# A change to a kernel

A Trainium2 kernel in raw Bass. Each change is traced through the code before it is run; then its result is given, and at the end why.

## The inputs

From the reference program:

~~~python
kernel_name = 'mk_audio_tower_d1_tok_audfeat512_r4_d3d364'
~~~

The reference program's inputs, by name, type and shape:

~~~text
x: float32 [8, 375, 128]
L0_tok_w_compress: float32 [64, 128, 1]
L0_tok_b_compress: float32 [64]
L0_tok_w_main: float32 [64, 64, 3]
L0_tok_b_main: float32 [64]
L0_tok_w_expand: float32 [128, 64, 1]
L0_tok_b_expand: float32 [128]
L0_tok_g_conv_norm: float32 [128]
L0_tok_b_conv_norm: float32 [128]
L0_tok_w_ff1: float32 [64, 128]
L0_tok_b_ff1: float32 [64]
L0_tok_w_ff2: float32 [128, 64]
L0_tok_b_ff2: float32 [128]
L0_tok_g_ff_norm: float32 [128]
L0_tok_b_ff_norm: float32 [128]
L0_attn_Wq: float32 [128, 128]
L0_attn_bq: float32 [128]
L0_attn_Wk: float32 [128, 128]
L0_attn_bk: float32 [128]
L0_ffn_gw1: float32 [128, 64]
L0_ffn_gb1: float32 [64]
L0_ffn_gw2: float32 [64, 8]
L0_ffn_gb2: float32 [8]
L0_ffn_we1: float32 [8, 128, 256]
L0_ffn_be1: float32 [8, 256]
L0_ffn_we2: float32 [8, 256, 128]
L0_ffn_be2: float32 [8, 128]
~~~

## The kernel

This version passes the check below. Parts that the changes do not touch are left out, as marked.

~~~python
from contextlib import ExitStack
import concourse.bass as bass
from concourse import mybir
B, T, D = 8, 375, 128
BN = 64
TP = T - 2
E, H = 8, 256
NJ = 3
P = T // NJ
ROWS = [len(range(j, TP, NJ)) for j in range(NJ)]
OFF = [sum(ROWS[:j]) for j in range(NJ)]
TE = TP + 1
HC = H // 128
NC = E * HC
KC = 72
EPS = 1e-5
SCALE = float(D) ** -0.5
LAG = {"a1": 0, "a2": 0, "a3": 0, "a3b": 0,
       "a4": 1, "a5": 1, "a6": 1, "a6b": 1,
       "s3a": 2, "s3b": 2, "b1": 2, "b2": 2,
       "sc": 3, "pt": 3, "at": 3, "atb": 3,
       "h1": 4, "g1": 4, "g2": 4, "g3": 4, "g4": 4,
       "moe": 5, "out": 6}
ORDER = [0, "s3a", "h1", 1, "g1", "out", 2, "a4", "a1", 3, "s3b", "g2", 4, "a5", "sc", 5, "a2", 6, "a6", 7,
         "pt", "b1", 8, "a6b", 9, "at", 10, "g3", "b2", 11, "a3", 12, "atb", 13, "g4", 14, "a3b", 15, "flush"]
STEPS = B + 6
def pieces(t):
    for name in ORDER:
        lag = LAG["moe" if name == "flush" or isinstance(name, int) else name]
        if 0 <= t - lag < B:
            yield name, t - lag
def audio_tower(nc, x, xt, wc, bc, wm, bm, we, be, g1, b1, wf1, bf1, wf2, bf2, g2, b2, wq, bq, wk, bk,
                gw1, gb1, gw2, gb2, we1, be1, we2, be2, out):
    fp32, fp32r, u32 = mybir.dt.float32, mybir.dt.float32r, mybir.dt.uint32
    ALU, ACT, AX = mybir.AluOpType, mybir.ActivationFunctionType, mybir.AxisListType
    with ExitStack() as ctx:
        def sb(name, shape, dt=fp32):
            return ctx.enter_context(nc.sbuf_tensor(name, shape, dt))
        def sem(name):
            return ctx.enter_context(nc.semaphore(name))
# ... lines 41 to 51 left out
        bias64 = sb("bias64", [BN, 8])
# ... lines 53 to 55 left out
        w1_sb = sb("w1_sb", [D, E, H])
        w1hi = sb("w1hi", [D, E, H], fp32r)
        w1lo = sb("w1lo", [D, E, H], fp32r)
# ... lines 59 to 66 left out
        th1, z1 = sb("th1", [BN, T]), sb("z1", [BN, T])
# ... lines 68 to 70 left out
        r1 = sb("r1", [P, NJ, D])
# ... lines 72 to 74 left out
        y_t = sb("y_t", [D, T])
        f1 = sb("f1", [BN, T])
# ... lines 77 to 85 left out
        xn_t = sb("xn_t", [D, TP])
        q_t = sb("q_t", [D, TE])
        k_t = sb("k_t", [D, TP])
        nmax = sb("nmax", [P, NJ])
        prob = sb("prob", [P, NJ, TP])
        psum_row = sb("psum_row", [P, NJ])
        rinv = sb("rinv", [P, NJ])
        prob_t = sb("prob_t", [P, NJ, TE])
        h2 = sb("h2", [P, B, NJ * D])
# ... lines 95 to 98 left out
        gh_t = sb("gh_t", [BN, TE])
# ... lines 100 to 117 left out
        c_t = sb("c_t", [KC, B, TE], fp32r)
        g_sb = [sb(f"g_sb{i}", [128, TP]) for i in range(2)]
        gs_sb = [sb(f"gs_sb{i}", [128, TP]) for i in range(4)]
        yo = sb("yo", [D, TE])
        ob = sb("ob", [P, NJ * D])
# ... lines 123 to 126 left out
        def bank(name):
            return ctx.enter_context(nc.psum_tensor(name, [128, 512], fp32))
        F = [bank(f"F{i}") for i in range(3)]
        PH = [bank(f"PH{i}") for i in range(2)]
        CB = [bank(f"CB{i}") for i in range(2)]
        PY = bank("PY")
# ... lines 133 to 136 left out
        S = {n: sem("s_" + n) for n in names}
# ... lines 138 to 141 left out
        s_rstd = [sem(f"s_rstd{i}") for i in range(4)]
        def wait(eng, name, value):
            if value > 0:
                eng.wait_ge(S[name], value)
        block = ctx.enter_context(nc.Block())
        @block.sync
        def _(sp):
            sp.dma_start(wc_sb[:], wc).then_inc(S["wearly"], 16)
            sp.dma_start(wm_sb[:], wm).then_inc(S["wearly"], 16)
            sp.dma_start(we_sb[:], we).then_inc(S["wearly"], 16)
            for b in range(B):
                sp.dma_start(xt_sb[:, b, :], xt[:, b, :]).then_inc(s_xt[b], 16)
                sp.dma_start(x_sb[:, b, :], x[b].rearrange("(p j) d -> p (j d)", j=NJ)).then_inc(s_x[b], 16)
            sp.dma_start(w1_sb[:], we1.rearrange("e d h -> d e h")).then_inc(S["wlate"], 16)
            sp.dma_start(w2_sb[:], we2.rearrange("e (c p) d -> p (e c) d", p=128)).then_inc(S["wlate"], 16)
            for t in range(STEPS + 1):
                for name, n in pieces(t):
                    if name == "a6b":
                        wait(sp, "y2", n + 1)
                        sp.dma_start(y2next[0:P - 1, :, :], y2[1:P, 0:2, :]).then_inc(S["shift"], 16)
                    if name == "out":
                        wait(sp, "ob", n + 1)
                        sp.dma_start(out[n, 0:TP - 1, :].rearrange("(p j) d -> p (j d)", j=NJ),
                                     ob[0:P - 1, :]).then_inc(S["out"], 16)
                        sp.dma_start(out[n, TP - 1:TP, :], ob[P - 1:P, 0:D]).then_inc(S["out"], 16)
            sp.wait_ge(S["out"], 32 * B)
        def pool_piece(pool, name, n):
            ln = {"a3": 0, "a6": 1, "s3a": 2, "at": 3}.get(name)
            if ln is not None:
                pool.wait_ge(s_ve[ln], n + 1)
                pool.tensor_tensor(rstd[ln][:], ve[ln][:], mhalf[:], ALU.pow).then_inc(s_rstd[ln], 1)
            if name == "a3b":
                wait(pool, "y", n + 1)
                pool.tensor_tensor(yb[:], y[:], rows[:, 3:4, :].broadcast_to([P, NJ, D]), ALU.add)\
                    .then_inc(S["yb"], 1)
        @block.gpsimd
        def _(pool):
            pool.memset(ident[:], 0.0).then_inc(S["ident"], 1)
            pool.memset(sel32[:], 0.0).then_inc(S["ident"], 1)
            pool.wait_ge(S["ident"], 2)
            pool.affine_select(out=ident[:], in_=ident[:], compare_op=ALU.not_equal, fill=1.0, base=0,
                               pattern=[[-1, 128]], channel_multiplier=1).then_inc(S["ident"], 1)
            for i, r in enumerate((0, 32)):
                pool.wait_ge(S["ident"], 3 + i)
                v = sel32[r:r + E, :, :]
                pool.affine_select(out=v, in_=v, compare_op=ALU.not_equal, fill=1.0, base=0,
                                   pattern=[[-1, E], [0, D]], channel_multiplier=1).then_inc(S["ident"], 1)
            pool.wait_ge(S["ident"], 5)
            pool.iota(iota_e[:], [[0, NJ], [1, E]], base=0, channel_multiplier=0,
                      allow_small_or_imprecise_dtypes=True).then_inc(S["init"], 1)
            pool.memset(mhalf[:], -0.5).then_inc(S["init"], 1)
            for v in (hc1[:, 0:1], hc1[:, T + 1:T + 2], q_t[:, TP:TE], prob_t[:, :, TP:TE], gh_t[:, TP:TE],
                      yo[:, TP:TE], y2next[:], c3[:], be2_sb[:]):
                pool.memset(v, 0.0).then_inc(S["init"], 1)
            for v in (xhi[:, :, TP:TE], xlo[:, :, TP:TE], c_t[:, :, TP:TE]):
                pool.memset(v.bitcast(fp32), 0.0).then_inc(S["init"], 1)
            pool.wait_ge(S["rows"], 16 * 6)
            for b in range(B):
                pool.wait_ge(s_x[b], 16)
                v = x_sb[:, b, :].rearrange("p (j d) -> p j d", j=NJ)
                pool.tensor_tensor(v, v, rows[:, 0:1, :].broadcast_to([P, NJ, D]), ALU.add).then_inc(S["xb"], 1)
                if b == 0:
                    first = list(pieces(0))
                    for name, n in first:
                        pool_piece(pool, name, n)
            pool.wait_ge(S["wsplit"], 1)
            pool.tensor_tensor(w1lo[:], w1_sb[:], w1hi[:].bitcast(fp32), ALU.subtract).then_inc(S["wsplit"], 1)
            for t in range(1, STEPS + 1):
                for name, n in pieces(t):
                    pool_piece(pool, name, n)
        @block.scalar
        def _(act):
            for i, b in enumerate((bc, bm, bf1, gb1)):
                act.dma_start(bias64[:, i:i + 1], b).then_inc(S["wearly"], 16)
            for i, b in enumerate((be, g1, b1, bf2, g2, b2)):
                act.dma_start(rows[:, i, :], b.broadcast_to([P, D])).then_inc(S["rows"], 16)
            for dst, src in ((wf1_sb[:], wf1), (wf2_sb[:], wf2), (wq_sb[:], wq), (wk_sb[:], wk), (gw1_sb[:], gw1),
# ... lines 219 to 226 left out
            act.wait_ge(S["wearly"], 16 * 7)
            act.activation(bias64[:, 4:6], bias64[:, 0:2], ACT.Copy, scale=0.5).then_inc(S["act"], 1)
            act.wait_ge(S["act"], 1)
            for t in range(STEPS + 1):
                for name, n in pieces(t):
                    if name == "a1":
                        wait(act, "a1", n + 1)
                        wait(act, "hc1", n)
                        act.activation(th1[:], F[0][0:BN, 0:T], ACT.Tanh, bias=bias64[:, 4:5], scale=0.5)
                        act.activation(z1[:], F[0][0:BN, 0:T], ACT.Identity, bias=bias64[:, 4:5], scale=0.5)\
                            .then_inc(S["z1"], 1)
                    if name == "a2":
                        wait(act, "a2", n + 1)
                        wait(act, "hc2", n)
                        act.activation(th2[:], F[0][0:BN, 0:T], ACT.Tanh, bias=bias64[:, 5:6], scale=0.5)
                        act.activation(z2[:], F[0][0:BN, 0:T], ACT.Identity, bias=bias64[:, 5:6], scale=0.5)\
                            .then_inc(S["z2"], 1)
                    if name == "a4":
                        wait(act, "a4", n + 1)
                        if n == 0:
                            act.wait_ge(S["wmid"], 16 * 12)
                        act.activation(y_t[:], F[2][:, 0:T], ACT.Copy).then_inc(S["yt"], 1)
                    if name == "a5":
                        wait(act, "a5", n + 1)
                        act.activation(f1[:], F[2][0:BN, 0:T], ACT.Gelu, bias=bias64[:, 2:3]).then_inc(S["f1"], 1)
                    if name == "s3a" and n == 0:
                        act.wait_ge(S["wlate"], 16 * 5)
                        act.activation(w1hi[:], w1_sb[:], ACT.Copy).then_inc(S["wsplit"], 1)
                    if name == "b1":
                        wait(act, "xn3", n + 1)
                        act.activation(xn3v[:, n, :], xn3[:].rearrange("p j d -> p (j d)"), ACT.Copy)\
                            .then_inc(S["xnv"], 1)
                        wait(act, "b1", n + 1)
                        act.activation(xn_t[:], F[2][:, 0:TP], ACT.Copy).then_inc(S["xnt"], 1)
                    if name == "b2":
                        wait(act, "kp", n + 1)
                        act.activation(k_t[:], F[2][:, 0:TP], ACT.Identity, bias=bias128[:, 1:2])\
                            .then_inc(S["k"], 1)
                    if name == "sc":
                        for j in range(NJ):
                            wait(act, "nmax", NJ * n + j + 1)
                            act.activation(prob[:, j, :], F[j][0:P, 0:TP], ACT.Exp, bias=nmax[:, j:j + 1],
                                           accum_out=psum_row[:, j:j + 1]).then_inc(S["prob"], 1)
                    if name == "g2":
                        wait(act, "le", n + 1)
                        act.activation(ge[:], le[:], ACT.Exp).then_inc(S["ge"], 1)
                    if name == "pt":
                        for c in (0, 2):
                            wait(act, "pt", NJ * n + c + 1)
                            act.activation(prob_t[0:ROWS[c], c, 0:TP], F[c][0:ROWS[c], 0:TP], ACT.Copy)\
                                .then_inc(S["pta"], 1)
                    if name == "h1":
                        wait(act, "h1", n + 1)
                        wait(act, "xs", n)
                        act.activation(x32[:], F[0][:, 0:TP], ACT.Copy).then_inc(S["x32"], 1)
                    if name == "g1":
                        wait(act, "g1", n + 1)
                        act.activation(gh_t[:, 0:TP], F[1][0:BN, 0:TP], ACT.Relu, bias=bias64[:, 3:4])\
                            .then_inc(S["gh"], 1)
                    if name == "g3":
                        wait(act, "dd", n + 1)
                        act.activation(th3[:], dd[:], ACT.Tanh, scale=0.5).then_inc(S["th3"], 1)
                    if name == "g4":
                        wait(act, "g4", n + 1)
                        act.activation(c_t[:, n, 0:TP], F[1][0:KC, 0:TP], ACT.Copy).then_inc(S["ct"], 1)
                    if isinstance(name, int):
                        k = name
                        wait(act, "l1", NC * n + k + 1)
                        wait(act, "gs", NC * n + k - 1)
                        act.activation(g_sb[k % 2][:], PH[k % 2][:, 0:TP], ACT.Gelu, bias=bias128[:, 2 + k:3 + k])\
                            .then_inc(S["gl"], 1)
                    if name == "flush":
                        wait(act, "l2", NC * (n + 1))
                        wait(act, "ot", n)
                        act.activation(yo[:, 0:TP], PY[:, 0:TP], ACT.Copy).then_inc(S["yo"], 1)
        @block.vector
        def _(dve):
            chain = [0]
            def link(ins):
                chain[0] += 1
                ins.then_inc(S["dve"], 1)
                dve.wait_ge(S["dve"], chain[0])
            def bc(ap):
                return ap.broadcast_to([P, NJ, E])
            def ln_stats(i, src):
                for j in range(NJ):
                    last = dve.bn_stats(stat[i][:, j, :], src[j])
                link(last)
                for j in range(NJ):
                    last = dve.bn_aggr(mv[i][:, j, :], stat[i][:, j, :])
                link(last)
                dve.tensor_scalar(ve[i][:], mv[i][:, :, 1], EPS, None, ALU.add).then_inc(s_ve[i], 1)
            def ln_apply(i, n, src, dst):
                dve.wait_ge(s_rstd[i], n + 1)
                for j in range(NJ):
                    last = dve.tensor_scalar(dst[j], src[j], mv[i][:, j, 0:1], rstd[i][:, j:j + 1],
                                             ALU.subtract, ALU.mult)
                return last
            def tiles(ap):
                return [ap[:, j, :] for j in range(NJ)]
            def flat_tiles(ap, n):
                return [ap[:, n, j * D:(j + 1) * D] for j in range(NJ)]
            def row(i):
                return rows[:, i:i + 1, :].broadcast_to([P, NJ, D])
            dve.wait_ge(S["ident"], 5)
            dve.tensor_copy(sel[:], sel32[:]).then_inc(S["init2"], 1)
            dve.wait_ge(S["wlate"], 16 * 5)
            link(dve.tensor_copy(be2hi[:], be2_sb[:]))
            link(dve.tensor_tensor(be2_sb[64:KC, :], be2_sb[64:KC, :], be2hi[64:KC, :].bitcast(fp32), ALU.subtract))
            dve.tensor_copy(be2hi[64:KC, :], be2_sb[64:KC, :]).then_inc(S["init2"], 1)
            for t in range(STEPS + 1):
                for name, n in pieces(t):
                    if name == "a1":
                        wait(dve, "z1", n + 1)
                        if n == 0:
                            dve.wait_ge(S["init"], 14)
                        dve.scalar_tensor_tensor(hc1[:, 1:T + 1], th1[:], 1.0, z1[:], ALU.add, ALU.mult)\
                            .then_inc(S["hc1"], 1)
                    if name == "a2":
                        wait(dve, "z2", n + 1)
                        dve.scalar_tensor_tensor(hc2[:], th2[:], 1.0, z2[:], ALU.add, ALU.mult)\
                            .then_inc(S["hc2"], 1)
                    if name == "a3":
                        wait(dve, "a3", n + 1)
                        wait(dve, "xb", n + 1)
                        link(dve.tensor_tensor(r1[:].rearrange("p j d -> p (j d)"), F[0][0:P, 0:NJ * D],
                                               x_sb[:, n, :], ALU.add))
                        ln_stats(0, tiles(r1))
                    if name == "a3b":
                        link(ln_apply(0, n, tiles(r1), tiles(n1)))
                        link(dve.tensor_tensor(n1[:], n1[:], row(1), ALU.mult))
                        wait(dve, "a4", n)
                        wait(dve, "yb", n)
                        dve.tensor_tensor(y[:], n1[:], row(2), ALU.add).then_inc(S["y"], 1)
                    if name == "a6":
                        wait(dve, "a6", n + 1)
                        wait(dve, "yb", n + 1)
                        link(dve.tensor_tensor(r2[:].rearrange("p j d -> p (j d)"), F[1][0:P, 0:NJ * D],
                                               yb[:].rearrange("p j d -> p (j d)"), ALU.add))
                        ln_stats(1, tiles(r2))
                    if name == "a6b":
                        link(ln_apply(1, n, tiles(r2), tiles(n2)))
                        link(dve.tensor_tensor(n2[:], n2[:], row(4), ALU.mult))
                        dve.tensor_tensor(y2[:], n2[:], row(5), ALU.add).then_inc(S["y2"], 1)
                    if name == "s3a":
                        wait(dve, "y2", n + 1)
# ... lines 373 to 380 left out
                    if name == "s3b":
                        wait(dve, "b1", n)
                        wait(dve, "xnv", n)
                        ln_apply(2, n, flat_tiles(h, n), tiles(xn3)).then_inc(S["xn3"], 1)
                    if name == "b2":
                        wait(dve, "qp", n + 1)
                        dve.tensor_scalar(q_t[:, 0:TP], F[1][:, 0:TP], bias128[:, 0:1], SCALE, ALU.add, ALU.mult)\
                            .then_inc(S["q"], 1)
                    if name == "sc":
                        for j in range(NJ):
                            wait(dve, "sc", NJ * n + j + 1)
                            dve.tensor_reduce(nmax[:, j:j + 1], F[j][0:P, 0:TP], AX.X, ALU.max, negate=True)\
                                .then_inc(S["nmax"], 1)
                    if name == "pt":
                        wait(dve, "pt", NJ * n + 2)
                        dve.tensor_copy(prob_t[0:ROWS[1], 1, 0:TP], F[1][0:ROWS[1], 0:TP]).then_inc(S["ptd"], 1)
                    if name == "at":
                        wait(dve, "prob", NJ * (n + 1))
                        link(dve.reciprocal(rinv[:], psum_row[:]))
                        wait(dve, "at", n + 1)
                        for j in range(NJ):
                            last = dve.scalar_tensor_tensor(flat_tiles(h2, n)[j], F[0][0:P, j * D:(j + 1) * D],
                                                            rinv[:, j:j + 1], flat_tiles(h, n)[j], ALU.mult, ALU.add)
                        link(last)
                        ln_stats(3, flat_tiles(h2, n))
                    if name == "atb":
                        wait(dve, "h1", n)
                        ln_apply(3, n, flat_tiles(h2, n), tiles(xn4)).then_inc(S["xn4"], 1)
                    if name == "h1":
                        wait(dve, "x32", n + 1)
                        link(dve.tensor_copy(xhi[:, n, 0:TP], x32[:]))
                        dve.tensor_tensor(xlo[:, n, 0:TP], x32[:], xhi[:, n, 0:TP].bitcast(fp32), ALU.subtract)\
                            .then_inc(S["xs"], 1)
                    if name == "g2":
                        wait(dve, "g2", n + 1)
                        link(dve.tensor_tensor(lg[:], F[2][0:P, 0:NJ * E].rearrange("p (j e) -> p j e", j=NJ),
                                               gb2_sb[:], ALU.add))
                        link(dve.tensor_reduce(lmax[:], lg[:], AX.X, ALU.max))
                        dve.tensor_tensor(le[:], lg[:], bc(lmax[:].unsqueeze(2)), ALU.subtract).then_inc(S["le"], 1)
                    if name == "g3":
                        wait(dve, "ge", n + 1)
# ... lines 422 to 426 left out
                        link(last)
                        dve.tensor_tensor(dd[:], top[:, :, 1], top[:, :, 0], ALU.subtract).then_inc(S["dd"], 1)
                        for j in range(NJ):
                            last = dve.max_index(topi[:, j, :], top[:, j, :], gp[:, j, :])
# ... lines 431 to 440 left out
                        link(dve.tensor_copy(chi[:], comb[:]))
                        wait(dve, "g4", n)
                        dve.tensor_copy(c3[:, :, 0:E], chi[:].bitcast(fp32))
                        dve.tensor_copy(c3[:, :, 64:64 + E], chi[:].bitcast(fp32))
# ... lines 445 to 453 left out
                    if name == "out":
                        wait(dve, "ot", n + 1)
                        wait(dve, "out", 32 * n)
                        dve.tensor_tensor(ob[:], F[2][0:P, 0:NJ * D], h2[:, n, :], ALU.add).then_inc(S["ob"], 1)
        @block.tensor
        def _(pe):
            reader = [None] * 3
            def claim(f, name, value):
                if reader[f]:
                    wait(pe, *reader[f])
                reader[f] = (name, value)
                return F[f]
            def transposes(dst, src, rows_of, off, width=D):
                for j in range(NJ):
                    last = pe.transpose(dst[0:width, off[j]:off[j] + rows_of[j]], src[0:rows_of[j], j, 0:width],
                                        ident[0:rows_of[j], 0:rows_of[j]])
                return last
            def second_layer(n, k):
                wait(pe, "gs", NC * n + k + 1)
                pe.matmul(PY[:, 0:TP], w2_sb[:, k, :], gs_sb[k % 4][:], start=False, stop=(k == NC - 1))\
                    .then_inc(S["l2"], 1)
            pe.wait_ge(S["ident"], 5)
            pe.wait_ge(S["wearly"], 16 * 7)
            for t in range(STEPS + 1):
                for name, n in pieces(t):
                    if name == "a1":
                        pe.wait_ge(s_xt[n], 16)
                        f = claim(0, "z1", n + 1)
                        pe.matmul(f[0:BN, 0:T], wc_sb[:], xt_sb[:, n, :], start=True, stop=True).then_inc(S["a1"], 1)
                    if name == "a2":
                        wait(pe, "hc1", n + 1)
                        f = claim(0, "z2", n + 1)
                        for k in range(3):
                            last = pe.matmul(f[0:BN, 0:T], wm_sb[:, k, :], hc1[:, k:k + T],
                                             start=(k == 0), stop=(k == 2))
                        last.then_inc(S["a2"], 1)
                    if name == "a3":
                        wait(pe, "hc2", n + 1)
                        f = claim(0, "ve0", n + 1)
                        for j in range(NJ):
                            last = pe.matmul(f[0:P, j * D:(j + 1) * D], hc2[:, j:T:NJ], we_sb[:],
                                             start=True, stop=True)
                        last.then_inc(S["a3"], 1)
                    if name == "a4":
                        wait(pe, "y", n + 1)
                        f = claim(2, "yt", n + 1)
                        transposes(f, y, [P] * NJ, [P * j for j in range(NJ)]).then_inc(S["a4"], 1)
                    if name == "a5":
                        wait(pe, "yt", n + 1)
                        if n == 0:
                            pe.wait_ge(S["wmid"], 16 * 12)
                        f = claim(2, "f1", n + 1)
                        pe.matmul(f[0:BN, 0:T], wf1_sb[:], y_t[:], start=True, stop=True).then_inc(S["a5"], 1)
                    if name == "a6":
                        wait(pe, "f1", n + 1)
                        f = claim(1, "ve1", n + 1)
                        for j in range(NJ):
                            last = pe.matmul(f[0:P, j * D:(j + 1) * D], f1[:, j * P:(j + 1) * P], wf2_sb[:],
                                             start=True, stop=True)
                        last.then_inc(S["a6"], 1)
                    if name == "b1":
                        wait(pe, "xn3", n + 1)
                        f = claim(2, "xnt", n + 1)
                        transposes(f, xn3, ROWS, OFF).then_inc(S["b1"], 1)
                    if name == "b2":
                        wait(pe, "xnt", n + 1)
                        f = claim(1, "q", n + 1)
                        pe.matmul(f[:, 0:TP], wq_sb[:], xn_t[:], start=True, stop=True).then_inc(S["qp"], 1)
                        f = claim(2, "k", n + 1)
                        pe.matmul(f[:, 0:TP], wk_sb[:], xn_t[:], start=True, stop=True).then_inc(S["kp"], 1)
                    if name == "sc":
                        wait(pe, "q", n + 1)
                        wait(pe, "k", n + 1)
                        for j in range(NJ):
                            f = claim(j, "prob", NJ * n + j + 1)
                            pe.matmul(f[0:P, 0:TP], q_t[:, OFF[j]:OFF[j] + P], k_t[:], start=True, stop=True)\
                                .then_inc(S["sc"], 1)
                    if name == "pt":
                        wait(pe, "prob", NJ * (n + 1))
                        for c in range(NJ):
                            f = claim(c, *(("ptd", n + 1) if c == 1 else ("pta", 2 * n + c // 2 + 1)))
                            for j in range(NJ):
                                last = pe.transpose(f[0:ROWS[c], OFF[j]:OFF[j] + ROWS[j]],
                                                    prob[0:ROWS[j], j, OFF[c]:OFF[c] + ROWS[c]],
                                                    ident[0:ROWS[j], 0:ROWS[j]])
                            last.then_inc(S["pt"], 1)
                    if name == "at":
                        wait(pe, "pta", 2 * (n + 1))
                        wait(pe, "ptd", n + 1)
                        wait(pe, "xnv", n + 1)
                        f = claim(0, "ve3", n + 1)
                        for j in range(NJ):
                            for c in range(NJ):
                                last = pe.matmul(f[0:P, j * D:(j + 1) * D],
                                                 prob_t[0:ROWS[c], c, OFF[j]:OFF[j] + P],
                                                 xn3v[0:ROWS[c], n, c * D:(c + 1) * D],
                                                 start=(c == 0), stop=(c == NJ - 1))
                        last.then_inc(S["at"], 1)
                    if name == "h1":
                        wait(pe, "xn4", n + 1)
                        f = claim(0, "x32", n + 1)
                        transposes(f, xn4, ROWS, OFF).then_inc(S["h1"], 1)
                    if name == "g1":
                        wait(pe, "x32", n + 1)
                        f = claim(1, "gh", n + 1)
                        pe.matmul(f[0:BN, 0:TP], gw1_sb[:], x32[:], start=True, stop=True).then_inc(S["g1"], 1)
                    if name == "g2":
                        wait(pe, "gh", n + 1)
                        f = claim(2, "le", n + 1)
                        for j in range(NJ):
                            last = pe.matmul(f[0:P, j * E:(j + 1) * E], gh_t[:, OFF[j]:OFF[j] + P], gw2_sb[:],
                                             start=True, stop=True)
                        last.then_inc(S["g2"], 1)
                    if name == "g4":
                        wait(pe, "c3", n + 1)
                        f = claim(1, "ct", n + 1)
                        transposes(f, c3, ROWS, OFF, KC).then_inc(S["g4"], 1)
                    if isinstance(name, int):
                        k, e = name, name // HC
                        if k == 0:
                            wait(pe, "ct", n + 1)
                            wait(pe, "xs", n + 1)
                            if n == 0:
                                pe.wait_ge(S["wsplit"], 2)
                                pe.wait_ge(S["init2"], 2)
                        if k % HC == 0:
# ... lines 580 to 589 left out
                        if k == 1:
                            wait(pe, "yo", n)
                            pe.matmul(PY[:, 0:TE], be2hi[:], c_t[:, n, :], start=True, stop=False)
                        if k >= 2:
                            second_layer(n, k - 2)
                    if name == "flush":
                        second_layer(n, NC - 2)
                        second_layer(n, NC - 1)
                    if name == "out":
                        wait(pe, "yo", n + 1)
                        f = claim(2, "ob", n + 1)
                        for j in range(NJ):
                            last = pe.transpose(f[0:P, j * D:(j + 1) * D], yo[:, OFF[j]:OFF[j] + P], ident[:])
                        last.then_inc(S["ot"], 1)
_OUT = (B, TP, D)
def kernel(x, L0_tok_w_compress, L0_tok_b_compress, L0_tok_w_main, L0_tok_b_main, L0_tok_w_expand,
# ... lines 606 to 610 left out
    from concourse.bass_utils import run_bass_kernel_spmd
    def a(v, *order):
        v = np.asarray(v)
        return np.ascontiguousarray(v.transpose(order) if order else v)
    def col(v):
        return a(v).reshape(-1, 1)
    def row(v):
        return a(v).reshape(1, -1)
    host = {
# ... lines 620 to 633 left out
    aps = {k: nc.dram_tensor(f"in_{k}", v.shape, mybir.dt.from_np(v.dtype), kind="ExternalInput").ap()
           for k, v in host.items()}
    aps["out"] = nc.dram_tensor("out_0", _OUT, mybir.dt.float32, kind="ExternalOutput").ap()
# ... lines 637 to 640 left out
~~~

## The check

Each version is built for the chip and then run in the instruction-level simulator with its race detector on. The run must end, and the outputs must be finite and agree with the reference within bounds. A version can fail by a data race, a semaphore race, a deadlock, NaN or inf, wrong values, a read of memory that it has not written, or a refusal by the build. The simulator fills memory that was never written with NaN and refuses most reads of bytes that still belong to an earlier tile.

## Change 1, to the kernel above

~~~diff
--- before.py
+++ after.py
@@ -20,12 +20,20 @@
        "s3a": 2, "s3b": 2, "b1": 2, "b2": 2,
        "sc": 3, "pt": 3, "at": 3, "atb": 3,
        "h1": 4, "g1": 4, "g2": 4, "g3": 4, "g4": 4,
-       "moe": 5, "out": 6}
-ORDER = [0, "s3a", "h1", 1, "g1", "out", 2, "a4", "a1", 3, "s3b", "g2", 4, "a5", "sc", 5, "a2", 6, "a6", 7,
-         "pt", "b1", 8, "a6b", 9, "at", 10, "g3", "b2", 11, "a3", 12, "atb", 13, "g4", 14, "a3b", 15, "flush"]
+       "w1": 2, "moe": 5, "yo": 6, "out": 6}
+PE_ORDER = [0, "h1", 1, "a4", 2, "a1", "g1", 3, "a5", 4, "g2", 5, "a2", "a6", 6, "sc", 7, 8, 9, "a3", "b1",
+            10, "pt", 11, "b2", 12, "out", 13, "at", 14, 15, "g4", "flush"]
+DVE_ORDER = [0, "s3a", 1, "h1", 2, 3, "a1", "s3b", 4, 5, "g2", 6, "a2", "a6", 7, "sc", 8, "a6b", 9, 10, "a3",
+             11, "pt", 12, "b2", "g3", 13, "out", "a3b", 14, "at", 15, "atb"]
+ACT_ORDER = [0, "yo", 1, "h1", 2, "a4", 3, "a1", "g1", 4, "a5", 5, 6, "a2", 7, "w1", 8, "g2", "sc", 9, 10, "b1",
+             11, "pt", 12, "b2", "g3", 13, 14, 15, "g4"]
+POOL_ORDER = ["s3a", "a6", "a3", "a3b", "at"]
+SP_ORDER = ["a6b", "out"]
 STEPS = B + 6
-def pieces(t):
-    for name in ORDER:
+SC_BANK = [2, 0, 1]
+PT_BANK = [1, 2, 0]
+def pieces(order, t):
+    for name in order:
         lag = LAG["moe" if name == "flush" or isinstance(name, int) else name]
         if 0 <= t - lag < B:
             yield name, t - lag
@@ -155,7 +163,7 @@
             sp.dma_start(w1_sb[:], we1.rearrange("e d h -> d e h")).then_inc(S["wlate"], 16)
             sp.dma_start(w2_sb[:], we2.rearrange("e (c p) d -> p (e c) d", p=128)).then_inc(S["wlate"], 16)
             for t in range(STEPS + 1):
-                for name, n in pieces(t):
+                for name, n in pieces(SP_ORDER, t):
                     if name == "a6b":
                         wait(sp, "y2", n + 1)
                         sp.dma_start(y2next[0:P - 1, :, :], y2[1:P, 0:2, :]).then_inc(S["shift"], 16)
@@ -201,13 +209,13 @@
                 v = x_sb[:, b, :].rearrange("p (j d) -> p j d", j=NJ)
                 pool.tensor_tensor(v, v, rows[:, 0:1, :].broadcast_to([P, NJ, D]), ALU.add).then_inc(S["xb"], 1)
                 if b == 0:
-                    first = list(pieces(0))
+                    first = list(pieces(POOL_ORDER, 0))
                     for name, n in first:
                         pool_piece(pool, name, n)
             pool.wait_ge(S["wsplit"], 1)
             pool.tensor_tensor(w1lo[:], w1_sb[:], w1hi[:].bitcast(fp32), ALU.subtract).then_inc(S["wsplit"], 1)
             for t in range(1, STEPS + 1):
-                for name, n in pieces(t):
+                for name, n in pieces(POOL_ORDER, t):
                     pool_piece(pool, name, n)
         @block.scalar
         def _(act):
@@ -228,12 +236,12 @@
             act.activation(bias64[:, 4:6], bias64[:, 0:2], ACT.Copy, scale=0.5).then_inc(S["act"], 1)
             act.wait_ge(S["act"], 1)
             for t in range(STEPS + 1):
-                for name, n in pieces(t):
+                for name, n in pieces(ACT_ORDER, t):
                     if name == "a1":
                         wait(act, "a1", n + 1)
                         wait(act, "hc1", n)
-                        act.activation(th1[:], F[0][0:BN, 0:T], ACT.Tanh, bias=bias64[:, 4:5], scale=0.5)
-                        act.activation(z1[:], F[0][0:BN, 0:T], ACT.Identity, bias=bias64[:, 4:5], scale=0.5)\
+                        act.activation(th1[:], F[2][0:BN, 0:T], ACT.Tanh, bias=bias64[:, 4:5], scale=0.5)
+                        act.activation(z1[:], F[2][0:BN, 0:T], ACT.Identity, bias=bias64[:, 4:5], scale=0.5)\
                             .then_inc(S["z1"], 1)
                     if name == "a2":
                         wait(act, "a2", n + 1)
@@ -245,11 +253,11 @@
                         wait(act, "a4", n + 1)
                         if n == 0:
                             act.wait_ge(S["wmid"], 16 * 12)
-                        act.activation(y_t[:], F[2][:, 0:T], ACT.Copy).then_inc(S["yt"], 1)
+                        act.activation(y_t[:], F[1][:, 0:T], ACT.Copy).then_inc(S["yt"], 1)
                     if name == "a5":
                         wait(act, "a5", n + 1)
-                        act.activation(f1[:], F[2][0:BN, 0:T], ACT.Gelu, bias=bias64[:, 2:3]).then_inc(S["f1"], 1)
-                    if name == "s3a" and n == 0:
+                        act.activation(f1[:], F[1][0:BN, 0:T], ACT.Gelu, bias=bias64[:, 2:3]).then_inc(S["f1"], 1)
+                    if name == "w1" and n == 0:
                         act.wait_ge(S["wlate"], 16 * 5)
                         act.activation(w1hi[:], w1_sb[:], ACT.Copy).then_inc(S["wsplit"], 1)
                     if name == "b1":
@@ -257,7 +265,7 @@
                         act.activation(xn3v[:, n, :], xn3[:].rearrange("p j d -> p (j d)"), ACT.Copy)\
                             .then_inc(S["xnv"], 1)
                         wait(act, "b1", n + 1)
-                        act.activation(xn_t[:], F[2][:, 0:TP], ACT.Copy).then_inc(S["xnt"], 1)
+                        act.activation(xn_t[:], F[0][:, 0:TP], ACT.Copy).then_inc(S["xnt"], 1)
                     if name == "b2":
                         wait(act, "kp", n + 1)
                         act.activation(k_t[:], F[2][:, 0:TP], ACT.Identity, bias=bias128[:, 1:2])\
@@ -265,7 +273,7 @@
                     if name == "sc":
                         for j in range(NJ):
                             wait(act, "nmax", NJ * n + j + 1)
-                            act.activation(prob[:, j, :], F[j][0:P, 0:TP], ACT.Exp, bias=nmax[:, j:j + 1],
+                            act.activation(prob[:, j, :], F[SC_BANK[j]][0:P, 0:TP], ACT.Exp, bias=nmax[:, j:j + 1],
                                            accum_out=psum_row[:, j:j + 1]).then_inc(S["prob"], 1)
                     if name == "g2":
                         wait(act, "le", n + 1)
@@ -273,7 +281,7 @@
                     if name == "pt":
                         for c in (0, 2):
                             wait(act, "pt", NJ * n + c + 1)
-                            act.activation(prob_t[0:ROWS[c], c, 0:TP], F[c][0:ROWS[c], 0:TP], ACT.Copy)\
+                            act.activation(prob_t[0:ROWS[c], c, 0:TP], F[PT_BANK[c]][0:ROWS[c], 0:TP], ACT.Copy)\
                                 .then_inc(S["pta"], 1)
                     if name == "h1":
                         wait(act, "h1", n + 1)
@@ -281,21 +289,21 @@
                         act.activation(x32[:], F[0][:, 0:TP], ACT.Copy).then_inc(S["x32"], 1)
                     if name == "g1":
                         wait(act, "g1", n + 1)
-                        act.activation(gh_t[:, 0:TP], F[1][0:BN, 0:TP], ACT.Relu, bias=bias64[:, 3:4])\
+                        act.activation(gh_t[:, 0:TP], F[0][0:BN, 0:TP], ACT.Relu, bias=bias64[:, 3:4])\
                             .then_inc(S["gh"], 1)
                     if name == "g3":
                         wait(act, "dd", n + 1)
                         act.activation(th3[:], dd[:], ACT.Tanh, scale=0.5).then_inc(S["th3"], 1)
                     if name == "g4":
                         wait(act, "g4", n + 1)
-                        act.activation(c_t[:, n, 0:TP], F[1][0:KC, 0:TP], ACT.Copy).then_inc(S["ct"], 1)
+                        act.activation(c_t[:, n, 0:TP], F[2][0:KC, 0:TP], ACT.Copy).then_inc(S["ct"], 1)
                     if isinstance(name, int):
                         k = name
                         wait(act, "l1", NC * n + k + 1)
                         wait(act, "gs", NC * n + k - 1)
                         act.activation(g_sb[k % 2][:], PH[k % 2][:, 0:TP], ACT.Gelu, bias=bias128[:, 2 + k:3 + k])\
                             .then_inc(S["gl"], 1)
-                    if name == "flush":
+                    if name == "yo":
                         wait(act, "l2", NC * (n + 1))
                         wait(act, "ot", n)
                         act.activation(yo[:, 0:TP], PY[:, 0:TP], ACT.Copy).then_inc(S["yo"], 1)
@@ -335,7 +343,7 @@
             link(dve.tensor_tensor(be2_sb[64:KC, :], be2_sb[64:KC, :], be2hi[64:KC, :].bitcast(fp32), ALU.subtract))
             dve.tensor_copy(be2hi[64:KC, :], be2_sb[64:KC, :]).then_inc(S["init2"], 1)
             for t in range(STEPS + 1):
-                for name, n in pieces(t):
+                for name, n in pieces(DVE_ORDER, t):
                     if name == "a1":
                         wait(dve, "z1", n + 1)
                         if n == 0:
@@ -349,7 +357,7 @@
                     if name == "a3":
                         wait(dve, "a3", n + 1)
                         wait(dve, "xb", n + 1)
-                        link(dve.tensor_tensor(r1[:].rearrange("p j d -> p (j d)"), F[0][0:P, 0:NJ * D],
+                        link(dve.tensor_tensor(r1[:].rearrange("p j d -> p (j d)"), F[2][0:P, 0:NJ * D],
                                                x_sb[:, n, :], ALU.add))
                         ln_stats(0, tiles(r1))
                     if name == "a3b":
@@ -389,17 +397,17 @@
                     if name == "sc":
                         for j in range(NJ):
                             wait(dve, "sc", NJ * n + j + 1)
-                            dve.tensor_reduce(nmax[:, j:j + 1], F[j][0:P, 0:TP], AX.X, ALU.max, negate=True)\
+                            dve.tensor_reduce(nmax[:, j:j + 1], F[SC_BANK[j]][0:P, 0:TP], AX.X, ALU.max, negate=True)\
                                 .then_inc(S["nmax"], 1)
                     if name == "pt":
                         wait(dve, "pt", NJ * n + 2)
-                        dve.tensor_copy(prob_t[0:ROWS[1], 1, 0:TP], F[1][0:ROWS[1], 0:TP]).then_inc(S["ptd"], 1)
+                        dve.tensor_copy(prob_t[0:ROWS[1], 1, 0:TP], F[PT_BANK[1]][0:ROWS[1], 0:TP]).then_inc(S["ptd"], 1)
                     if name == "at":
                         wait(dve, "prob", NJ * (n + 1))
                         link(dve.reciprocal(rinv[:], psum_row[:]))
                         wait(dve, "at", n + 1)
                         for j in range(NJ):
-                            last = dve.scalar_tensor_tensor(flat_tiles(h2, n)[j], F[0][0:P, j * D:(j + 1) * D],
+                            last = dve.scalar_tensor_tensor(flat_tiles(h2, n)[j], F[1][0:P, j * D:(j + 1) * D],
                                                             rinv[:, j:j + 1], flat_tiles(h, n)[j], ALU.mult, ALU.add)
                         link(last)
                         ln_stats(3, flat_tiles(h2, n))
@@ -454,7 +462,7 @@
                     if name == "out":
                         wait(dve, "ot", n + 1)
                         wait(dve, "out", 32 * n)
-                        dve.tensor_tensor(ob[:], F[2][0:P, 0:NJ * D], h2[:, n, :], ALU.add).then_inc(S["ob"], 1)
+                        dve.tensor_tensor(ob[:], F[0][0:P, 0:NJ * D], h2[:, n, :], ALU.add).then_inc(S["ob"], 1)
         @block.tensor
         def _(pe):
             reader = [None] * 3
@@ -475,10 +483,10 @@
             pe.wait_ge(S["ident"], 5)
             pe.wait_ge(S["wearly"], 16 * 7)
             for t in range(STEPS + 1):
-                for name, n in pieces(t):
+                for name, n in pieces(PE_ORDER, t):
                     if name == "a1":
                         pe.wait_ge(s_xt[n], 16)
-                        f = claim(0, "z1", n + 1)
+                        f = claim(2, "z1", n + 1)
                         pe.matmul(f[0:BN, 0:T], wc_sb[:], xt_sb[:, n, :], start=True, stop=True).then_inc(S["a1"], 1)
                     if name == "a2":
                         wait(pe, "hc1", n + 1)
@@ -489,20 +497,20 @@
                         last.then_inc(S["a2"], 1)
                     if name == "a3":
                         wait(pe, "hc2", n + 1)
-                        f = claim(0, "ve0", n + 1)
+                        f = claim(2, "ve0", n + 1)
                         for j in range(NJ):
                             last = pe.matmul(f[0:P, j * D:(j + 1) * D], hc2[:, j:T:NJ], we_sb[:],
                                              start=True, stop=True)
                         last.then_inc(S["a3"], 1)
                     if name == "a4":
                         wait(pe, "y", n + 1)
-                        f = claim(2, "yt", n + 1)
+                        f = claim(1, "yt", n + 1)
                         transposes(f, y, [P] * NJ, [P * j for j in range(NJ)]).then_inc(S["a4"], 1)
                     if name == "a5":
                         wait(pe, "yt", n + 1)
                         if n == 0:
                             pe.wait_ge(S["wmid"], 16 * 12)
-                        f = claim(2, "f1", n + 1)
+                        f = claim(1, "f1", n + 1)
                         pe.matmul(f[0:BN, 0:T], wf1_sb[:], y_t[:], start=True, stop=True).then_inc(S["a5"], 1)
                     if name == "a6":
                         wait(pe, "f1", n + 1)
@@ -513,7 +521,7 @@
                         last.then_inc(S["a6"], 1)
                     if name == "b1":
                         wait(pe, "xn3", n + 1)
-                        f = claim(2, "xnt", n + 1)
+                        f = claim(0, "xnt", n + 1)
                         transposes(f, xn3, ROWS, OFF).then_inc(S["b1"], 1)
                     if name == "b2":
                         wait(pe, "xnt", n + 1)
@@ -525,13 +533,13 @@
                         wait(pe, "q", n + 1)
                         wait(pe, "k", n + 1)
                         for j in range(NJ):
-                            f = claim(j, "prob", NJ * n + j + 1)
+                            f = claim(SC_BANK[j], "prob", NJ * n + j + 1)
                             pe.matmul(f[0:P, 0:TP], q_t[:, OFF[j]:OFF[j] + P], k_t[:], start=True, stop=True)\
                                 .then_inc(S["sc"], 1)
                     if name == "pt":
                         wait(pe, "prob", NJ * (n + 1))
                         for c in range(NJ):
-                            f = claim(c, *(("ptd", n + 1) if c == 1 else ("pta", 2 * n + c // 2 + 1)))
+                            f = claim(PT_BANK[c], *(("ptd", n + 1) if c == 1 else ("pta", 2 * n + c // 2 + 1)))
                             for j in range(NJ):
                                 last = pe.transpose(f[0:ROWS[c], OFF[j]:OFF[j] + ROWS[j]],
                                                     prob[0:ROWS[j], j, OFF[c]:OFF[c] + ROWS[c]],
@@ -541,7 +549,7 @@
                         wait(pe, "pta", 2 * (n + 1))
                         wait(pe, "ptd", n + 1)
                         wait(pe, "xnv", n + 1)
-                        f = claim(0, "ve3", n + 1)
+                        f = claim(1, "ve3", n + 1)
                         for j in range(NJ):
                             for c in range(NJ):
                                 last = pe.matmul(f[0:P, j * D:(j + 1) * D],
@@ -555,7 +563,7 @@
                         transposes(f, xn4, ROWS, OFF).then_inc(S["h1"], 1)
                     if name == "g1":
                         wait(pe, "x32", n + 1)
-                        f = claim(1, "gh", n + 1)
+                        f = claim(0, "gh", n + 1)
                         pe.matmul(f[0:BN, 0:TP], gw1_sb[:], x32[:], start=True, stop=True).then_inc(S["g1"], 1)
                     if name == "g2":
                         wait(pe, "gh", n + 1)
@@ -566,7 +574,7 @@
                         last.then_inc(S["g2"], 1)
                     if name == "g4":
                         wait(pe, "c3", n + 1)
-                        f = claim(1, "ct", n + 1)
+                        f = claim(2, "ct", n + 1)
                         transposes(f, c3, ROWS, OFF, KC).then_inc(S["g4"], 1)
                     if isinstance(name, int):
                         k, e = name, name // HC
@@ -597,7 +605,7 @@
                         second_layer(n, NC - 1)
                     if name == "out":
                         wait(pe, "yo", n + 1)
-                        f = claim(2, "ob", n + 1)
+                        f = claim(0, "ob", n + 1)
                         for j in range(NJ):
                             last = pe.transpose(f[0:P, j * D:(j + 1) * D], yo[:, OFF[j]:OFF[j] + P], ident[:])
                         last.then_inc(S["ot"], 1)
~~~

### Trace

1. Hunks, in order.
- `LAG` gains `"w1": 2` and `"yo": 6`. One shared `ORDER` becomes five per-engine orders; `SC_BANK = [2, 0, 1]` and `PT_BANK = [1, 2, 0]` appear.
- SP and Pool loops use their own orders. Pool's `first` list is now built from `POOL_ORDER`.
- ACT: a1 reads F[2], a4 and a5 F[1], b1 F[0], g1 F[0], g4 F[2]; sc and pt use the tables. The `w1hi` copy moves from "s3a" to "w1". The PY copy moves from "flush" to "yo".
- DVE: a3 reads F[2], at F[1], out F[0]; sc and pt use the tables.
- PE: the matching `claim` bank numbers change.

2. Does every reader use its producer's bank? On PE, a1, a3, g2, b2's k, sc j=0, pt c=1 and g4 claim 2. a4, a5, a6, b2's q, sc j=2, pt c=0 and at claim 1. a2, h1, g1, b1, sc j=1, pt c=2 and out claim 0. ACT reads a1 F[2], a2 F[0], a4/a5 F[1], b1 F[0], k F[2], h1/g1 F[0], g4 F[2]. DVE reads a3 F[2], a6 F[1], q F[1], g2 F[2], at F[1], out F[0]. All pairs agree.

3. Can a bank be overwritten before it is read? `claim` waits for the reader noted at the previous claim of that bank, in PE's own emission order, so reordering carries the wait along. For example, in a middle step F[2] goes a1 (z1), g2 (le), sc0 (prob), a3 (ve0), pt1 (ptd), k, g4 (ct). Each name is incremented after the PSUM read: `le` and `ve0` follow a linked read, and ACT's `z1` is on the second of two ACT reads, in a strict FIFO queue. These stay ordered.

4. The yo move. The PY copy of sample n runs at t = n+6 under `wait(act, "l2", NC * (n + 1))`; PE's flush(n) was at t = n+5. PE's k=1 for sample n+1, also at t = n+6, does `wait(pe, "yo", n)` with its own n, so it needs the copy of the previous sample. ACT places "yo" after 0 and before 1, so PE piece 0, ACT 0, ACT yo, PE piece 1 follow on. `ot` for the sample before came one step earlier. This closes.

5. Middle step, t around 6, with all engines live. PE's sc claims need `le` (DVE g2, before DVE 6), `z2` (ACT a2, after ACT 6) and `ve1` (DVE a6, after DVE 6), all reachable with PE 6 issued. PE a3 and b1 need prob 1 and 2 of this sample, from ACT sc, which needs `nmax` from DVE sc after DVE 7; ACT 7 is before it. PE pt needs `ve0` (DVE a3 after 10) and `xnt` (ACT b1 after 10), and PE 10 precedes pt. PE b2 needs `pta` and `ptd`, after ACT 11 and DVE 11. PE at needs `q`, DVE b2 after 12. Pool runs s3a, a6, a3, a3b, at, and DVE's ve2, ve1, ve0, y, ve3 come in that order. No cycle appears in steady state from the printed lines; DVE's integer pieces and the CB lines are partly left out.

6. Prologue, Pool. At t=0, `pieces(POOL_ORDER, 0)` gives a3(0) and a3b(0) only. Pool runs them after the first xb add, adds the other seven samples, then stops at `pool.wait_ge(S["wsplit"], 1)`. Only beyond it does `for t in range(1, STEPS + 1)` begin, so a6(0), a3(1) and a3b(1) lie behind that wait. Who raises `wsplit` to 1?

7. The printed increments of `wsplit` are ACT's `act.activation(w1hi[:], w1_sb[:], ACT.Copy).then_inc(S["wsplit"], 1)` and Pool's own, which comes after its wait. PE waits for 2, which matches those two exactly. So the first must come from ACT, now under `if name == "w1" and n == 0`, at t=2.

8. ACT before that point. At t=0: a1(0), a2(0). At t=1: a4(0), a1(1), a5(0), a2(1). At t=2, `ACT_ORDER` without pieces whose lag exceeds 2 is a4(1), a1(2), a5(1), a2(2), w1(0), b1(0), b2(0). So a4(1) precedes w1, where the old order put "s3a" second in the list, ahead of "a4".

9. Can ACT pass a4(1)? It does `wait(act, "a4", n + 1)`, value 2. PE's a4(1) at t=2 first does `wait(pe, "y", n + 1)`, also 2. The second `y` increment is DVE's a3b(1) at t=1, whose `ln_apply(0, n, ...)` does `dve.wait_ge(s_rstd[i], n + 1)`: s_rstd[0] ≥ 2. That increment is Pool's a3 with n=1, behind the `wsplit` wait of step 6.

10. Is there another way for these values to arrive? `s_rstd[0]` is raised only in `pool_piece`, once for a3(0) so far. DVE stops even earlier in t=1, at a6b(0), which needs s_rstd[1] ≥ 1 from Pool's a6(0), also behind the wait. `S["a4"]` stands at 1 from a4(0). The loop is ACT a4(1) → PE a4(1) → DVE a3b(1) → Pool a3(1) → `wsplit` → ACT w1, later in the same ACT queue. The Trainium skill's PSUM page calls the ScalarE, VectorE and GpSimdE queues strict FIFO, so w1 cannot overtake a4(1).

11. Does the hold come before any other fault? Up to t=1 the claims are ordered as in step 3: a1(0), a2(0), a3(0), then a4(0), a1(1), a5(0), a2(1), a6(0), a3(1), each bank behind its last reader. No operand there changes its shape or leaves the bytes previously written. The output is never reached.

12. Weighing. The bank remap and the steady-state orders close. The start-up does not: moving the `w1hi` split behind "a4", "a1", "a5" and "a2" of t=2 on ACT, while Pool holds all its t=1 work behind that split, makes a cycle that no timing breaks. The forecast is a run that stops with ACT, PE, DVE and Pool waiting on each other.

Verdict before the run: it deadlocks (chance of passing: 3 in 100).

### Result

The version deadlocked.

~~~text
DeadlockException: Deadlock detected!
simulate(): machine quiescent with 23 timeline(s) still parked — deadlock:
  core 0 I-1046: parked on SemWait { wait: SyncWait { sync_type: semaphore, id: 187, ant_name: Some("s_rstd1"), wait_mode: sem_ge_imm, wait_value: Some(1), wait_reg: None }, receive_overhead_ns: 7 }
  core 0 I-167: parked on SemWait { wait: SyncWait { sync_type: semaphore, id: 108, ant_name: Some("s_wsplit"), wait_mode: sem_ge_imm, wait_value: Some(1), wait_reg: None }, receive_overhead_ns: 35 }
[cut]
~~~

## Trying a fix

Steps 8 to 10 found this fault. I-1046, waiting for `s_rstd1` at 1, is DVE's a6b(0); I-167, waiting for `s_wsplit` at 1, is Pool; the rest is cut. The repair must put "w1" ahead of "a4" in `ACT_ORDER`.

~~~diff
--- before.py
+++ after.py
@@ -26,5 +26,5 @@
 DVE_ORDER = [0, "s3a", 1, "h1", 2, 3, "a1", "s3b", 4, 5, "g2", 6, "a2", "a6", 7, "sc", 8, "a6b", 9, 10, "a3",
              11, "pt", 12, "b2", "g3", 13, "out", "a3b", 14, "at", 15, "atb"]
-ACT_ORDER = [0, "yo", 1, "h1", 2, "a4", 3, "a1", "g1", 4, "a5", 5, 6, "a2", 7, "w1", 8, "g2", "sc", 9, 10, "b1",
+ACT_ORDER = [0, "yo", 1, "h1", 2, "w1", "a4", 3, "a1", "g1", 4, "a5", 5, 6, "a2", 7, 8, "g2", "sc", 9, 10, "b1",
              11, "pt", 12, "b2", "g3", 13, 14, 15, "g4"]
 POOL_ORDER = ["s3a", "a6", "a3", "a3b", "at"]
~~~

At t=2 ACT now reaches w1(0) first. Its t=1 pieces end with a2(1), which needs only DVE's a1(1), ahead of a6b(0), so Pool gets `wsplit` and proceeds. The `wlate` wait rests on loads likely all issued before the loops. Nothing changes in the other steps, since the copy runs once. The remaining risk is a second fault in the new orders that the hold hid, such as one in the left-out DVE or CB lines. Chance of passing: 90 in 100.

The patched version passed the check.

The run confirms that the new place of "w1" ends the hold and that no second fault shows; the patched version was not run on a chip. The patch cures the fault. It gives up the copy's later place, so a4(1) again queues behind it, and Pool still holds its t=1 work. "Must put" is too strong: `"w1": 1` in `LAG` would also place the copy before a4(1). "Needs only DVE's a1(1)" is false: ACT's a2(1) also has `wait(act, "hc2", n)`, DVE's a2(0); that too stands ahead of a6b(0), so `w1` is still reached. The `wlate` remark guessed at left-out lines.

## Why change 1 failed

The rule is from the code: a semaphore wait on an in-order queue holds everything behind it, so the operation that ends the wait may not stand behind work that needs something held behind that wait. The Trainium skill's PSUM page calls the ScalarE, VectorE and GpSimdE queues strict FIFO.

In the passing kernel "s3a" came second in `ORDER`, before "a4", so at t=2 ACT made the copy first. A chip would hang likewise (not run).

The trace in hindsight. The forecast before the first run was right. Steps 6 to 10 decided it, and they hold; step 10 already named DVE's earlier stop.

Step 5 rested partly on left-out DVE and CB lines. The patched version's pass, with the same bank tables and PE, DVE and Pool orders, and with ACT's differing only in the place of "w1", settles that doubt for the simulator.

To carry over. When a one-time set-up operation is moved later in one engine's order, find every engine that waits for it, before its loop or inside it, and check that nothing now ahead of the operation depends on work behind that wait.
